# A change to a kernel

A Trainium2 kernel in raw Bass. Each change is traced through the code before it is run; then its result is given, and at the end why.

## The inputs

From the reference program:

~~~python
kernel_name = 'mk_adj_preln_d2_adj_r2_984c3d'
~~~

The reference program's inputs, by name, type and shape:

~~~text
x: float32 [32, 256, 128]
adj: float32 [256, 256]
L0_gnn_W1: float32 [256, 128]
L0_gnn_b1: float32 [256]
L0_gnn_g1: float32 [256]
L0_gnn_be1: float32 [256]
L0_gnn_W2: float32 [128, 256]
L0_gnn_b2: float32 [128]
L0_gnn_g2: float32 [128]
L0_gnn_be2: float32 [128]
L1_gnn_Wg0: float32 [128, 128]
L1_gnn_bg0: float32 [128]
L1_gnn_Wg1: float32 [128, 128]
L1_gnn_bg1: float32 [128]
L1_gnn_Wih: float32 [4, 512, 128]
L1_gnn_Whh: float32 [4, 512, 128]
L1_gnn_bih: float32 [4, 512]
L1_gnn_bhh: float32 [4, 512]
~~~

## The kernel

This version passes the check below. Parts that the changes do not touch are left out, as marked.

~~~python
import concourse.bass as bass
from concourse import mybir
from contextlib import ExitStack
F32 = mybir.dt.float32
F32R = mybir.dt.float32r
ALU = mybir.AluOpType
ACT = mybir.ActivationFunctionType
AX = mybir.AxisListType
P = 128
KIB = 1024
def gnn_lstm_kernel(nc, x, adj, W1, b1, g1, be1, W2, b2, g2, be2,
                    Wg0, bg0, Wg1, bg1, Wih, Whh, bih, bhh, out):
    B, N, D = x.shape
    TT = N // P
    HH = W1.shape[0] // P
    GB = 4
    NG = B // GB
    GC = GB * N
    BANK = 512
    CHUNKS = NG // 2
    CB = 2 * GB
    SKIP = Wih.shape[0]
# ... lines 23 to 25 left out
    R_B1, R_G1, R_BE1 = 0, HH, 2 * HH
# ... lines 27 to 29 left out
    R_BG = R_BHH + SKIP * GATES
    ROWS = R_BG + 2
    ctx = ExitStack()
    with ctx:
# ... lines 34 to 39 left out
        def at(name, shape, dt, offset):
            return nc.alloc_sbuf_tensor_at(name, shape, dt, offset=base + offset)
        NMAT = 2 * SKIP - 1
        SLOTS = 4
        AT_X, AT_Z, AT_Z2, AT_WL, AT_Y, AT_S, AT_R, AT_SMALL = (
            k * KIB for k in (0, 32, 96, 128, 156, 164, 180, 196))
        x_row = at("x_row", [P, B, TT, D], F32, AT_X)
        z1 = at("z1", [P, HH, NG, GC], F32, AT_Z)
        h_hi = at("h_hi", [P, CHUNKS, CB * N], F32R, AT_Z)
        h_lo = at("h_lo", [P, CHUNKS, CB * N], F32R, AT_Z + 32 * KIB)
        z2 = at("z2", [P, NG, GC], F32, AT_Z2)
        agg_hi = at("agg_hi", [P, 2, GC], F32R, AT_Z2)
        agg_lo = at("agg_lo", [P, 2, GC], F32R, AT_Z2 + 8 * KIB)
        ones = at("ones", [P, P], F32, AT_Z2 + 16 * KIB)
        ahat_hi = at("ahat_hi", [P, TT, N], F32R, AT_Z2 + 20 * KIB)
        ahat_lo = at("ahat_lo", [P, TT, N], F32R, AT_Z2 + 26 * KIB)
        raw_2 = at("raw_2", [P, HH * P], F32, AT_Z2 + 28 * KIB)
        raw_g = at("raw_g", [P, 2, D], F32, AT_Z2 + 29 * KIB)
        raw_v = at("raw_v", [ROWS, D], F32, AT_Z2 + 31 * KIB)
        normed2 = at("normed2", [P, 2, TT, GB, D], F32, AT_Z2)
        w1_hi = at("w1_hi", [P, HH, P], F32R, AT_Z2 + 22 * KIB)
        w1_lo = at("w1_lo", [P, HH, P], F32R, AT_Z2 + 23 * KIB)
        adj_t = at("adj_t", [P, TT, N], F32, AT_Z2 + 24 * KIB)
        mid_hi = at("mid_hi", [P, CHUNKS, BANK], F32R, AT_Z2)
        mid_lo = at("mid_lo", [P, CHUNKS, BANK], F32R, AT_Z2 + 8 * KIB)
        cell = at("cell", [P, CHUNKS, BANK], F32, AT_Z2 + 16 * KIB)
        sum_even = at("sum_even", [P, P, CB], F32, AT_Z2 + 24 * KIB)
        sum_odd = [at(f"sum_odd{k}", [P, P, CB], F32, offset)
                   for k, offset in enumerate((AT_Z2 + 28 * KIB, AT_R + 8 * KIB, AT_R + 12 * KIB))]
        wl_hi = at("wl_hi", [P, NMAT, GATES, P], F32R, AT_WL)
        wl_lo = at("wl_lo", [P, NMAT, GATES, P], F32R, AT_WL + NMAT * 2 * KIB)
        normed = at("normed", [P, 2, TT, GB, D], F32, AT_Y)
        y_col = at("y_col", [P, 2, GC], F32, AT_Y)
        s_hi = at("s_hi", [P, 2, GC], F32R, AT_S)
        s_lo = at("s_lo", [P, 2, GC], F32R, AT_S + 8 * KIB)
        r_t = at("r_t", [P, 2, GC], F32, AT_R)
        g_hi = at("g_hi", [P, 2, GC], F32R, AT_Z2 + 8 * KIB)
        g_lo = at("g_lo", [P, 2, GC], F32R, AT_R + 8 * KIB)
# ... lines 78 to 83 stand in the diff
        raw_1 = at("raw_1", [P, HH, D], F32, AT_Z + 52 * KIB)
        ahat_t = at("ahat_t", [P, TT, N], F32, AT_Z + 54 * KIB)
        lnst1 = at("lnst1", [P, CHUNKS, 2 * RG, 6], F32, AT_Z + 60 * KIB)
        lnt1 = at("lnt1", [P, CHUNKS, 6, 2 * RG], F32, AT_Z + 62 * KIB)
        w1_t = at("w1_t", [P, HH, P], F32, AT_Z + 56 * KIB)
        s_t = at("s_t", [P, 2, GC], F32, AT_S)
        adj_f = at("adj_f", [P, TT, N], F32, AT_S + 12 * KIB)
        agg_t = at("agg_t", [P, 2, GC], F32, AT_Z2)
        raw_l = at("raw_l", [P, NMAT, GATES, D], F32, AT_R)
        small = {"at": AT_SMALL}
        def sb(name, shape, dt=F32):
            t = at(name, shape, dt, small["at"])
            small["at"] += -(-row_bytes(shape) // 32) * 32
            return t
        ident = sb("ident", [P, P])
        ident_r = sb("ident_r", [P, P], F32R)
        adj_hi = sb("adj_hi", [P, TT, N], F32R)
        adj_lo = sb("adj_lo", [P, TT, N], F32R)
        wg_hi = sb("wg_hi", [P, P], F32R)
        wg_lo = sb("wg_lo", [P, P], F32R)
        wg_1 = sb("wg_1", [P, P])
        bias_rows = sb("bias_rows", [P, 2, N])
        vec = sb("vec", [P, ROWS])
        lbias = sb("lbias", [P, SKIP * GATES])
        mv = sb("mv", [P, 3, 2])
        sc_a = sb("sc_a", [P, 3])
        sh_a = sb("sh_a", [P, 3])
        deg = sb("deg", [P, 5, TT])
        bnt = sb("bnt", [P, 4, HH])
# ... lines 113 to 116 left out
        rstd1 = sb("rstd1", [P, CHUNKS, 2 * RG])
        shift1 = sb("shift1", [P, CHUNKS, 2 * RG])
        rstd = sb("rstd", [P, 2, RG])
        shift = sb("shift", [P, 2, RG])
        ps = ctx.enter_context(nc.psum_tensor("ps", [P, 8, BANK], F32))
        def both(first):
            return ps[:, first:first + 2, :].rearrange("p a c -> p (a c)")
        def sem(name):
            return ctx.enter_context(nc.semaphore(name))
        ld_adj, ld_w1, ld_w, ld_vec, ld_lstm = (sem(n) for n in ("ld_adj", "ld_w1", "ld_w", "ld_vec", "ld_lstm"))
        EARLY = 3
        LOADS = [(0, GB // 2), (GB // 2, GB // 2), (GB, GB)] + [(c * CB, CB) for c in range(1, CHUNKS)]
        ld_x = [sem(f"ld_x{n}") for n in range(len(LOADS))]
        BATCHES = [(g * GB, GB) for g in range(EARLY, 4)] + [(c * CB, CB) for c in range(2, CHUNKS)]
        FIRST_STATS = 2 * EARLY + len(BATCHES)
        FIRST_TILES = NG + EARLY
        FIRST_TAILS = NG - EARLY
        const_ready = sem("const_ready")
        adj_ps, adj_sb = sem("adj_ps"), sem("adj_sb")
        sums_ps = sem("sums_ps")
        scaled, ahat_ps = sem("scaled"), sem("ahat_ps")
        ahat_head, ahat_ready = sem("ahat_head"), sem("ahat_ready")
        w1_ps, w1_head, w1_ready = sem("w1_ps"), sem("w1_head"), sem("w1_ready")
        vec_ps, w2_ps, w2_sb = sem("vec_ps"), sem("w2_ps"), sem("w2_sb")
        early_ps, early_sb = sem("early_ps"), sem("early_sb")
        w1_whole, ahat_whole = sem("w1_whole"), sem("ahat_whole")
        rs_ps = sem("rs_ps")
        rs_read = sem("rs_read")
        whole_bank = sem("whole_bank")
        seeded_1, seeded_2 = sem("seeded_1"), sem("seeded_2")
        ident_ready = sem("ident_ready")
        wl_ps, wl_head, wl_done = sem("wl_ps"), sem("wl_head"), sem("wl_done")
        step = sem("step")
        pstep = sem("pstep")
        var_ready, root_ready = sem("var_ready"), sem("root_ready")
        st_ready, stat_ready = sem("st_ready"), sem("stat_ready")
# ... lines 153 to 158 stand in the diff
        y_ready, y_ps, x1_ready = sem("y_ready"), sem("y_ps"), sem("x1_ready")
        n_ready, n_head, n_tail = sem("n_ready"), sem("n_head"), sem("n_tail")
        agg2_ps, agg2_head, agg2_tail = (sem(n) for n in ("agg2_ps", "agg2_head", "agg2_tail"))
        r_ps, r_sb = sem("r_ps"), sem("r_sb")
        u_ps, u_head, u_tail = sem("u_ps"), sem("u_head"), sem("u_tail")
        h_ps, h_head, h_tail = sem("h_ps"), sem("h_head"), sem("h_tail")
        gates_ps = sem("gates_ps")
        gates_sb = sem("gates_sb")
        c_ready, tc_ready, h_done = sem("c_ready"), sem("tc_ready"), sem("h_done")
        even_ready, odd_ready = sem("even_ready"), sem("odd_ready")
        out_ps, row_ready = sem("out_ps"), sem("row_ready")
        out_done = sem("out_done")
        ACT_TILES = RG // 4
        def whole(g):
            return 2 * g + 2 if g < 2 else g + 3
        LSTM_BANK = {4: 3, 5: 0, 6: 1}
        HB = GB // 2
        def half_rows(v, h):
# ... lines 177 to 179 left out
        def batch_rows(first, graphs):
            return slice(first % CB // GB * RG, (first % CB + graphs) // GB * RG)
        def half_of_group(v, h):
            return half_tiles(v.rearrange("p (t b d) -> p t b d", t=TT, b=GB), h)
        STEPS = []
        for w in range(1, SKIP + 1):
            windows = N // w
            parts = -(-windows * CB // BANK)
            for part in range(parts):
                first, end = (-(-windows * k // parts) for k in (part, part + 1))
                for s in range(w):
                    STEPS.append((w, s, first, end - first))
# ... lines 192 to 216 left out
        UNIT, PIECE, ROW_BANK = {}, {}, {}
# ... lines 218 to 246 left out
        def cell_of(c, n):
            w, s, first, count = STEPS[n]
# ... lines 249 to 262 left out
        def _(sp):
            def load_x(n):
                first, graphs = LOADS[n]
                sp.dma_start(x_row[:, first:first + graphs, :, :],
                             x[first:first + graphs, :, :].rearrange("b (p t) d -> p b t d", t=TT)).then_inc(ld_x[n], 16)
# ... lines 268 to 273 left out
            sp.dma_start(raw_2[:, :], W2).then_inc(ld_w, 16)
# ... lines 275 to 280 left out
            for row, v in ((R_B1, b1), (R_G1, g1), (R_BE1, be1)):
                sp.dma_start(raw_v[row:row + HH, :], v.rearrange("(k p) -> k p", p=P)).then_inc(ld_vec, 16)
            for row, v in ((R_B2, b2), (R_G2, g2), (R_BE2, be2)):
                sp.dma_start(raw_v[row:row + 1, :], v.rearrange("(k p) -> k p", p=P)).then_inc(ld_vec, 16)
            for row, v in ((R_BG, bg0), (R_BG + 1, bg1)):
                sp.dma_start(raw_v[row:row + 1, :], v.rearrange("(k p) -> k p", p=P)).then_inc(ld_vec, 16)
            for row, v in ((R_BIH, bih), (R_BHH, bhh)):
                sp.dma_start(raw_v[row:row + SKIP * GATES, :], v.rearrange("w (q p) -> (w q) p", p=P)).then_inc(ld_vec, 16)
# ... lines 289 to 295 left out
        def _(pool):
            pool.memset(ident[:, :], 0.0).then_inc(const_ready, 1)
# ... lines 298 to 300 left out
            pool.memset(ones[:, :], 1.0).then_inc(const_ready, 1)
# ... lines 302 to 304 left out
            def link(instruction):
                links["value"] = links["value"] + 1
                instruction.then_inc(pstep, 1)
                pool.wait_ge(pstep, links["value"])
# ... lines 309 to 311 left out
            def layernorm_stats(n, stats, temps, rstd_, shift_, tiles):
# ... lines 313 to 327 left out
                pool.tensor_scalar(rstd_, half_r, 2.0, None, ALU.mult).then_inc(stat_ready, 1)
# ... lines 329 to 341 left out
            for g in range(EARLY):
                c, k = divmod(g, 2)
                rows = slice(k * RG, (k + 1) * RG)
                for h in range(2):
# ... lines 346 to 350 left out
                    pool.tensor_tensor(shift_, less_mean, root_, ALU.mult).then_inc(stat_ready, 1)
# ... lines 352 to 359 left out
            for n, (first, graphs) in enumerate(BATCHES):
                c, rows = first // CB, batch_rows(first, graphs)
                half_r, v4, less_mean2 = (lnt1[:, c, t, rows] for t in (2, 4, 5))
                pool.wait_ge(st_ready, 2 * EARLY + n + 1)
                link(pool.tensor_tensor(half_r, v4, powers[:, 0:v4.shape[-1]], ALU.pow))
                pool.tensor_tensor(shift1[:, c, rows], less_mean2, half_r, ALU.mult)
                pool.tensor_scalar(rstd1[:, c, rows], half_r, 2.0, None, ALU.mult).then_inc(stat_ready, 1)
                pool.wait_ge(stat_ready, 2 * EARLY + n + 1)
# ... lines 368 to 372 left out
            for g, h in ((g, h) for g in range(2) for h in range(2)):
# ... lines 374 to 377 left out
                pool.tensor_tensor(shift_, less_mean, root_, ALU.mult).then_inc(stat_ready, 1)
# ... lines 379 to 391 left out
        def _(pe):
# ... lines 393 to 415 left out
            def early_product(g):
                for c in range(2):
                    cols = slice(c * BANK, (c + 1) * BANK)
                    pe.wait_ge(early_sb, 2 * g + c + 1)
                    for hh in range(HH):
                        if g:
                            pe.wait_ge(z1_sb, 2 * (g - 1) + hh + 1)
# ... lines 423 to 426 left out
            def weights_1(g, hh, c):
                cols = slice(c * BANK, (c + 1) * BANK)
                return three(ps[:, 4 + 2 * hh + c, :], w1_hi[:, hh, :], w1_lo[:, hh, :],
                             agg_hi[:, g % 2, cols], agg_lo[:, g % 2, cols], True, True)
            def aggregate_1(g):
                pe.wait_ge(n_tail, g - EARLY + 1)
                if g - 2 < EARLY:
                    pe.wait_ge(early_sb, 2 * (g - 2) + 2)
                else:
                    pe.wait_ge(agg_tail, g - 2 - EARLY + 1)
                aggregate(g % 2, ahat_hi, ahat_lo, agg_ps)
            def first_product(g):
                pe.wait_ge(agg_tail, g - EARLY + 1)
                for hh in range(HH):
                    pe.wait_ge(z1_sb, 2 * (g - 1) + hh + 1)
                    for c in range(2):
                        last = weights_1(g, hh, c)
                    last.then_inc(z1_ps, 1)
            pe.wait_ge(const_ready, 3)
            pe.wait_ge(ld_adj, 16)
            for t in range(TT):
                for n in range(TT):
                    last = pe.matmul(ps[:, 7, t:t + 1], raw_a[:, n, t:N:TT], ones[:, 0:1], start=n == 0, stop=n == TT - 1)
            last.then_inc(sums_ps, 1)
            for m in range(TT):
                for n in range(TT):
                    last = pe.transpose(ps[:, 0, m * N + n * P:m * N + (n + 1) * P],
                                        raw_a[:, n, m:N:TT], ident[:, :])
            last.then_inc(adj_ps, 1)
            pe.wait_ge(scaled, 1)
            for m in range(TT):
                for n in range(TT):
                    last = pe.transpose(ps[:, 4 + m, n * P:(n + 1) * P],
                                        a_norm[:, n, m:N:TT], ident[:, :])
                last.then_inc(ahat_ps, 1)
            pe.wait_ge(ld_w1, 16)
            for k in range(HH):
                last = pe.transpose(ps[:, 6, k * P:(k + 1) * P], raw_1[:, k, :], ident[:, :])
            last.then_inc(w1_ps, 1)
            pe.wait_ge(ahat_whole, TT)
            pe.wait_ge(adj_sb, 1)
            early_aggregate(0)
            pe.wait_ge(w1_whole, 1)
            for g in range(1, EARLY):
                early_product(g - 1)
                early_aggregate(g)
            pe.wait_ge(ahat_ready, 1)
            pe.wait_ge(w1_ready, 1)
            aggregate_1(EARLY)
            early_product(EARLY - 1)
# ... lines 477 to 524 stand in the diff
                        last = pe.transpose(ps[:, bank + t, b * D:(b + 1) * D],
                                            y_col[:, k, b * N + t:(b + 1) * N:TT], ident[:, :])
                last.then_inc(y_ps, 1)
            for k, h in ((k, h) for k in range(2) for h in range(2)):
                pe.wait_ge(y_ready, 2 * k + h + 1)
                if (k, h) == (1, 1):
                    pe.wait_ge(wl_done, 5)
                for t in range(TT):
                    for b in range(HB):
                        first = (h * HB + b) * N + t
                        last = pe.transpose(ps[:, (4, 2)[k] + h, (t * HB + b) * D:(t * HB + b + 1) * D],
                                            y_col[:, k, first:first + N - t:TT], ident[:, :])
                last.then_inc(y_ps, 1)
            def first_aggregate(k, h):
                pe.wait_ge(n_act, FIRST_TILES + 2 * k + h + 1)
                pe.wait_ge(n_head, FIRST_TILES + 2 * k + h + 1)
                for b in range(h * HB, (h + 1) * HB):
                    for m in range(TT):
                        rows = slice((m * GB + b) * D, (m * GB + b + 1) * D)
                        last = pe.matmul(ps[:, 2 * k + h, (b % 2) * N:(b % 2 + 1) * N], s_t[:, k, rows], adj_f[:, m, :],
                                         start=m == 0 and b % 2 == 0, stop=m == TT - 1, skip_group_check=True)
# ... lines 546 to 557 left out
            def first_weights(i, k):
                pe.wait_ge(seeded_1, 2 * i + k + 1)
                for c in range(2):
                    pe.wait_ge(agg2_tail, 2 * (2 * i + k) + c + 1)
                    dst = ps[:, 4 + 2 * k + c, :]
                    cols = slice(c * BANK, (c + 1) * BANK)
                    three(dst, wg_hi[:, :], wg_lo[:, :], g_hi[:, k, cols], g_lo[:, k, cols],
                          False, True).then_inc(r_ps, 1)
            def second_weights(i, k, rows_of):
                if rows_of:
                    pe.wait_ge(x1_ready, whole(rows_of))
                for n in range(GB * TT):
                    if n % 4 == 0:
                        pe.wait_ge(r_sb, 2 * (2 * i + k) + n // 4 + 1)
                    cols = slice(n // TT * N + n % TT, (n // TT + 1) * N, TT)
# ... lines 573 to 576 left out
            def second_aggregate(i, k, graphs=range(GB)):
                pe.wait_ge(seeded_2, 2 * i + k + 1)
                for b in graphs:
                    if b % 2 == 0:
                        pe.wait_ge(u_tail, 2 * (2 * i + k) + b // 2 + 1)
                    for m in range(TT):
                        cols = slice(b * N + m * P, b * N + (m + 1) * P)
# ... lines 584 to 611 left out
            pe.wait_ge(z2_sb, 2 + NG)
# ... lines 613 to 617 left out
            pe.wait_ge(wl_done, NMAT)
# ... lines 619 to 639 left out
            def last_unit():
                c, n = final_unit
                w, s, first, count = STEPS[n]
# ... lines 643 to 657 left out
            def unit(c, n, within):
                w, s, first, count = STEPS[n]
                u = UNIT[c, n]
                cols = count * CB
                x_hi, x_lo = (seq(t, c, w, s, first, count) for t in (h_hi, h_lo))
                if w == 1:
                    pe.wait_ge(h_tail, 2 + (2 * c + 2 if u < 2 else NG))
                    if u == 1:
                        pe.wait_ge(h_tail, 2 + NG - 1)
# ... lines 667 to 716 left out
        def _(act):
            def normalise(dst, n, i, k, rstd_, shift_, tiles):
                for m in range(RG - tiles, RG):
                    t, b = divmod(m, GB)
                    last = act.activation(dst[:, k, t, b, :], x_row[:, i * CB + (k * GB + b), t, :], ACT.Identity,
                                          bias=shift_[:, m:m + 1], scale=rstd_[:, m:m + 1])
# ... lines 723 to 728 left out
            def rows_head(src, n, k):
                act.wait_ge(n_ready, n + 1)
                act.activation(s_hi[:, k, :], src[:, k, :, :, :].rearrange("p t b d -> p (t b d)"),
                               ACT.Relu).then_inc(n_head, 1)
            def early_rows(g, h):
# ... lines 734 to 738 left out
                for b in range(h * HB, (h + 1) * HB):
                    m = k * RG + GB + b
                    last = act.activation(normed[:, k, 1, b, :], x_row[:, g * GB + b, 1, :], ACT.Identity,
                                          bias=shift1[:, c, m:m + 1], scale=rstd1[:, c, m:m + 1])
                last.then_inc(n_act, 1)
            def early_rows_out(g, h):
# ... lines 745 to 749 left out
                act.activation(half_of_group(s_t[:, k, :], h), half_tiles(normed[:, k, :, :, :], h),
                               ACT.Relu).then_inc(n_head, 1)
            def early_aggregate_out(g, h):
                cols = slice(h * BANK, (h + 1) * BANK)
                act.wait_ge(early_ps, 2 * g + h + 1)
                act.activation(agg_t[:, g % 2, cols], ps[:, 2 * (g % 2) + h, :], ACT.Copy).then_inc(early_sb, 1)
            def aggregate_head(g):
                act.wait_ge(agg_ps, g - EARLY + 1)
                act.activation(agg_hi[:, g % 2, :], both(2 * (g % 2)), ACT.Copy).then_inc(agg_head, 1)
            def hidden(g):
                for hh in range(HH):
                    act.wait_ge(z1_ps, 2 * g + hh + 1)
                    act.activation(z1[:, hh, g, :], both(4 + 2 * hh), ACT.Copy).then_inc(z1_sb, 1)
            def next_rows_1(g):
                c, k = divmod(g, 2)
                batch = [n for n, (first, graphs) in enumerate(BATCHES) if first <= g * GB < first + graphs][0]
                act.wait_ge(stat_ready, 2 * EARLY + batch + 1)
                if g - 2 < EARLY:
                    act.wait_ge(n_head, 2 * (g - 2) + 2)
                else:
                    act.wait_ge(n_tail, g - 2 - EARLY + 1)
                rows = slice(k * RG, (k + 1) * RG)
                normalise(normed, EARLY + g, c, k, rstd1[:, c, rows], shift1[:, c, rows], ACT_TILES)
                if g - 2 < EARLY:
                    act.wait_ge(early_ps, 2 * (g - 2) + 2)
                else:
                    act.wait_ge(agg_ps, g - 2 - EARLY + 1)
                rows_head(normed, EARLY + g, k)
            act.wait_ge(adj_ps, 1)
            for m in range(TT):
                last = act.activation(adj_t[:, m, :].rearrange("p (j s) -> p s j", s=TT),
                                      ps[:, 0, m * N:(m + 1) * N].rearrange("p (s j) -> p s j", s=TT), ACT.Copy)
# ... lines 782 to 784 left out
            act.activation(ahat_t[:, 0, :].rearrange("p (j s) -> p s j", s=TT),
                           ps[:, 4, 0:N].rearrange("p (s j) -> p s j", s=TT), ACT.Identity,
                           scale=dinv[:, 0:1]).then_inc(ahat_whole, 1)
# ... lines 788 to 791 left out
            act.activation(w1_t[:, :, :].rearrange("p k c -> p (k c)"), ps[:, 6, 0:HH * P], ACT.Copy).then_inc(w1_whole, 1)
# ... lines 793 to 799 left out
            act.activation(w1_hi[:, :, :], w1_t[:, :, :], ACT.Copy).then_inc(w1_head, 1)
            act.wait_ge(ahat_whole, TT)
            act.activation(ahat_hi[:, :, :], ahat_t[:, :, :], ACT.Copy).then_inc(ahat_head, 1)
            for g in range(2, EARLY):
                hidden(g - 2)
                for h in range(2):
                    early_rows(g, h)
                    early_aggregate_out(g - 1, h)
                    early_rows_out(g, h)
            hidden(EARLY - 2)
            next_rows_1(EARLY)
            for h in range(2):
                early_aggregate_out(EARLY - 1, h)
            next_rows_1(EARLY + 1)
            for g in range(EARLY, NG):
                aggregate_head(g)
                if g == EARLY:
                    hidden(g - 1)
                if g + 2 < NG:
# ... lines 819 to 835 stand in the diff
            act.wait_ge(bn2_ready, 1)
            def batchnormed(i, k):
                act.wait_ge(y_ps, whole(2 * i + k - 2))
                if 2 * i + k == NG - 1:
                    act.wait_ge(z2_sb, 2 + NG)
                act.activation(y_col[:, k, :], z2[:, 2 * i + k, :], ACT.Identity,
                               bias=sh_a[:, 2:3], scale=sc_a[:, 2:3]).then_inc(y_ready, 1)
            def tanh_c(c, n):
                w, s, first, count = STEPS[n]
                u, cols = UNIT[c, n], count * CB
                act.wait_ge(c_ready, u + 1)
                act.activation(gate[:, u % SLOTS, 2, 0:cols], cell_of(c, n), ACT.Tanh).then_inc(tc_ready, 1)
            def last_gates_in(before):
                c, n = final_unit
                u, w = UNIT[c, n], STEPS[n][0]
                act.wait_ge(h_done, u - SLOTS + 1)
                g_ = gate[:, u % SLOTS, :, :]
                def taken(f, half):
                    act.wait_ge(gates_ps, gate_half_at(f, half))
                    col = (w - 1) * GATES + f
                    act.activation(g_[:, f, columns(half)], ps[:, half_bank(f, half), 0:BANK // 2],
                                   ACT.Tanh if f == 2 else ACT.Sigmoid,
                                   bias=lbias[:, col:col + 1]).then_inc(gates_sb, 1)
# ... lines 859 to 873 left out
            def gates_in(c, n, before):
                w, s, first, count = STEPS[n]
                cols, u = count * CB, UNIT[c, n]
                if u >= SLOTS:
                    act.wait_ge(h_done, u - SLOTS + 1)
                for f in gates_of(n):
                    act.wait_ge(gates_ps, GATE_AT[u, f])
                    col = (w - 1) * GATES + f
                    act.activation(gate[:, u % SLOTS, f, 0:cols], ps[:, bank_of(u, f), 0:cols],
                                   ACT.Tanh if f == 2 else ACT.Sigmoid,
                                   bias=lbias[:, col:col + 1]).then_inc(gates_sb, 1)
                    if f == 2 and before:
                        tanh_c(*before)
            def aggregated_head(i, k):
                act.wait_ge(agg2_ps, whole(2 * i + k))
                for c in range(2):
                    act.activation(g_hi[:, k, c * BANK:(c + 1) * BANK], ps[:, 2 * k + c, :], ACT.Copy).then_inc(agg2_head, 1)
            def first_aggregated_head(k, c):
                act.wait_ge(agg2_ps, 2 * k + c + 1)
                act.activation(g_hi[:, k, c * BANK:(c + 1) * BANK], ps[:, 2 * k + c, :], ACT.Copy).then_inc(agg2_head, 1)
            def first_weights_out(i, k):
                for c in range(2):
                    act.wait_ge(r_ps, 2 * (2 * i + k) + c + 1)
                    act.activation(r_t[:, k, c * BANK:(c + 1) * BANK], ps[:, 4 + 2 * k + c, :], ACT.Relu).then_inc(r_sb, 1)
            def seed(layer, k, done):
                act.activation(both(4 + 2 * k).rearrange("p (b t) -> p b t", b=GB),
                               bias_rows[:, layer, :].unsqueeze(1).broadcast_to((P, GB, N)), ACT.Copy).then_inc(done, 1)
# ... lines 901 to 909 left out
            def second_weights_head(i, k):
                for c in range(2):
                    act.wait_ge(u_ps, 2 * (2 * i + k) + c + 1)
                    act.activation(g_hi[:, k, c * BANK:(c + 1) * BANK], ps[:, 2 * k + c, :], ACT.Copy).then_inc(u_head, 1)
            def layers_head(i, k):
                act.wait_ge(h_ps, 2 * i + k + 1)
                act.activation(of_group(h_hi, i, k), by_node(4 + 2 * k), ACT.Relu).then_inc(h_head, 1)
# ... lines 917 to 947 left out
            def first_batchnormed(k, h):
                cols = slice(h * BANK, (h + 1) * BANK)
                act.activation(y_col[:, k, cols], z2[:, k, cols], ACT.Identity,
                               bias=sh_a[:, 2:3], scale=sc_a[:, 2:3]).then_inc(y_ready, 1)
            def first_rows(k, h):
# ... lines 953 to 955 left out
                for b in range(h * HB, (h + 1) * HB):
                    m = GB + b
                    last = act.activation(tiles[:, 1, b, :], x_row[:, k * GB + b, 1, :], ACT.Relu,
                                          bias=shift[:, k, m:m + 1], scale=rstd[:, k, m:m + 1])
                last.then_inc(n_act, 1)
                act.wait_ge(n_ready, FIRST_TILES + n + 1)
                act.activation(tiles[:, 0, h * HB:(h + 1) * HB, :], normed2[:, k, 0, h * HB:(h + 1) * HB, :],
                               ACT.Relu).then_inc(n_head, 1)
# ... lines 964 to 967 left out
            act.activation(z2[:, NG - 1, :], both(6), ACT.Copy).then_inc(z2_sb, 1)
# ... lines 969 to 998 left out
            for i in range(1, CHUNKS):
                graph_layers(i, i + 1 < CHUNKS, i + 3 < CHUNKS)
# ... lines 1001 to 1011 left out
        def _(dve):
            for s in (z2_sb, h_tail):
                dve.sem_inc(s, 2)
            links = {"value": 0}
            def link(instruction):
                links["value"] = links["value"] + 1
                instruction.then_inc(step, 1)
                dve.wait_ge(step, links["value"])
            def split(head, tail, src):
                link(dve.tensor_copy(head, src))
                return dve.tensor_tensor(tail, src, head.bitcast(F32), ALU.subtract)
            def rows_tail(src, n, k):
                dve.wait_ge(n_head, n + 1)
                dve.scalar_tensor_tensor(out=s_lo[:, k, :], in0=src[:, k, :, :, :].rearrange("p t b d -> p (t b d)"),
                                         scalar=0.0, in1=s_hi[:, k, :].bitcast(F32), op0=ALU.max,
                                         op1=ALU.subtract).then_inc(n_tail, 1)
            def row_stats(i, k):
                for t in range(TT):
                    for b in range(GB):
                        last = dve.bn_stats(lnst[:, k, t * GB + b, :], x_row[:, i * CB + (k * GB + b), t, :])
                last.then_inc(st_ready, 1)
            def batchnorm_affine(n, stats, first, width, rows, done):
                for k, s in enumerate(stats):
                    last = dve.bn_aggr(mv[:, first + k, :], s)
                link(last)
                mean, var = mv[:, first:first + width, 0], mv[:, first:first + width, 1]
# ... lines 1038 to 1049 stand in the diff
                    dve.scalar_tensor_tensor(out=shift_, in0=d, scalar=scale, in1=beta, op0=ALU.mult,
                                             op1=ALU.add).then_inc(done, 1)
                else:
                    link(dve.tensor_tensor(d, d, scale, ALU.mult))
                    dve.tensor_tensor(shift_, d, beta, ALU.add).then_inc(done, 1)
            def row_tiles(g, graphs):
                ready = [n for n, (first, count) in enumerate(LOADS) if first <= g * GB + graphs[0] < first + count][0]
                dve.wait_ge(ld_x[ready], 16)
                c, k = divmod(g, 2)
                for b in graphs:
                    for t in range(TT):
                        last = dve.bn_stats(lnst1[:, c, k * RG + t * GB + b, :], x_row[:, g * GB + b, t, :])
                return last
            def early_stats(g, h):
                link(row_tiles(g, range(h * HB, (h + 1) * HB)))
            def early_affine(g, h):
                c, k = divmod(g, 2)
                rows = slice(k * RG, (k + 1) * RG)
                for t in range(TT):
                    for b in range(h * HB, (h + 1) * HB):
                        last = dve.bn_aggr(first_mv[:, t * GB + b, :], lnst1[:, c, k * RG + t * GB + b, :])
                link(last)
                mean, var = (half_rows(first_mv[:, :, v], h) for v in range(2))
                dve.tensor_scalar(half_rows(lnt1[:, c, 5, rows], h), mean, -1.0, None, ALU.mult)
# ... lines 1074 to 1080 left out
            def batch_stats(n):
                first, graphs = BATCHES[n]
                for g in range(first // GB, (first + graphs) // GB):
                    last = row_tiles(g, range(GB))
                link(last)
                c, rows = first // CB, batch_rows(first, graphs)
# ... lines 1087 to 1091 left out
                link(dve.tensor_tensor(both_, stats[:, :, 2], stats[:, :, 5], ALU.add))
                dve.tensor_tensor(sq, diff, diff, ALU.mult)
                dve.tensor_scalar(less_mean2, mean2, -1.0, None, ALU.mult)
                link(dve.tensor_scalar(v4, both_, 4.0 / D, 4.0 * EPS, ALU.mult, ALU.add))
                dve.tensor_tensor(v4, v4, sq, ALU.add).then_inc(st_ready, 1)
            def aggregate_tail(g):
                dve.wait_ge(agg_head, g - EARLY + 1)
                dve.tensor_tensor(agg_lo[:, g % 2, :], both(2 * (g % 2)), agg_hi[:, g % 2, :].bitcast(F32),
                                  ALU.subtract).then_inc(agg_tail, 1)
            def hidden_stats(g):
                for hh in range(HH):
                    dve.wait_ge(z1_sb, 2 * g + hh + 1)
                    for c in range(2):
                        dve.bn_stats(st1[:, hh, 2 * g + c, :],
                                     z1[:, hh, g, c * BANK:(c + 1) * BANK]).then_inc(step, 1)
                        links["value"] = links["value"] + 1
# ... lines 1108 to 1111 left out
            for t in range(TT):
                last = dve.tensor_tensor(ahat_t[:, t, 0:P], raw_a[:, t, t:N:TT], ident[:, :], ALU.mult)
            link(last)
            link(dve.reduce_sum(diag, ahat_t[:, :, 0:P], axis=AX.X))
            link(dve.scalar_tensor_tensor(out=rest, in0=row, scalar=1.0, in1=diag, op0=ALU.add, op1=ALU.subtract))
# ... lines 1117 to 1121 left out
            for t in range(TT):
                block_ = raw_a[:, t, t:N:TT]
                last = dve.tensor_tensor(block_, block_, ident[:, :], ALU.add)
            link(last)
            dve.wait_ge(root_ready, 1)
            for t in range(TT):
                last = dve.tensor_scalar(a_norm[:, t, :], raw_a[:, t, :], dinv[:, t:t + 1], None, ALU.mult)
            last.then_inc(scaled, 1)
            early_stats(0, 1)
            dve.wait_ge(ahat_ps, 2)
            dve.tensor_scalar(ahat_t[:, 1, :].rearrange("p (j s) -> p s j", s=TT),
                              ps[:, 5, 0:N].rearrange("p (s j) -> p s j", s=TT), dinv[:, 1:2], None,
                              ALU.mult).then_inc(ahat_whole, 1)
            early_affine(0, 1)
            for g, h in [(g, h) for g in range(1, EARLY) for h in range(2)]:
                early_stats(g, h)
                early_affine(g, h)
            batch_stats(0)
            w1_parts()
            hidden_stats(0)
            batch_stats(1)
            hidden_stats(1)
# ... lines 1144 to 1159 stand in the diff
                                         ALU.mult)
            last.then_inc(rs_read, 1)
            dve.tensor_tensor(lbias[:, :], vec[:, R_BIH:R_BIH + SKIP * GATES], vec[:, R_BHH:R_BHH + SKIP * GATES], ALU.add)
            dve.tensor_copy(ident_r[:, :], ident[:, :])
            split(adj_hi[:, :, :], adj_lo[:, :, :], adj_t[:, :, :])
            dve.tensor_copy(adj_f[:, :, :], adj_t[:, :, :])
            dve.wait_ge(ld_w, 48)
            split(wg_hi[:, :], wg_lo[:, :], raw_g[:, 0, :])
            dve.tensor_copy(wg_1[:, :], raw_g[:, 1, :])
            def lstm_tail(n, bank):
                dve.wait_ge(wl_head, n + 1)
                dve.tensor_tensor(wl_lo[:, n, :, :].rearrange("p q c -> p (q c)"), bank,
                                  wl_hi[:, n, :, :].rearrange("p q c -> p (q c)").bitcast(F32),
                                  ALU.subtract).then_inc(wl_done, 1)
            def second_out(i, k):
                dve.wait_ge(z2_ps, 2 * i + k + 1)
                dve.tensor_copy(z2[:, 2 * i + k, :], both(4 + 2 * k)).then_inc(z2_sb, 1)
                dve.wait_ge(z2_sb, 2 + 2 * i + k + 1)
                for c in range(2):
                    dve.bn_stats(st2[:, 2 * (2 * i + k) + c, :],
                                 z2[:, 2 * i + k, c * BANK:(c + 1) * BANK]).then_inc(step, 1)
            with dve.Fori(0, CHUNKS - 1) as i:
# ... lines 1182 to 1184 left out
            lstm_tail(CHUNKS - 1, ps[:, CHUNKS - 1, :])
            second_out(CHUNKS - 1, 0)
            for c in range(2):
                dve.wait_ge(z2_ps, NG + c)
                dve.bn_stats(st2[:, 2 * NG - 2 + c, :], ps[:, 6 + c, :]).then_inc(last_stats, 1)
            links["value"] = links["value"] + NG * 2 - 2
            dve.wait_ge(step, links["value"])
            dve.wait_ge(last_stats, 2)
            batchnorm_affine(2, [st2[:, :, :]], HH, 1, (R_B2, R_G2, R_BE2), bn2_ready)
# ... lines 1194 to 1200 left out
            def first_half_group(k, h):
# ... lines 1202 to 1204 left out
                link(dve.tensor_tensor(rows, ps[:, (4, 2)[k] + h, :].rearrange("p (t b d) -> p t b d", t=TT, b=HB), rows, ALU.add))
# ... lines 1206 to 1216 left out
            def first_aggregated_tail(k, c):
                cols = slice(c * BANK, (c + 1) * BANK)
# ... lines 1219 to 1221 left out
            def aggregated_tail(i, k):
                for c in range(2):
                    cols = slice(c * BANK, (c + 1) * BANK)
# ... lines 1225 to 1227 left out
            def second_weights_tail(i, k):
                for c in range(2):
                    cols = slice(c * BANK, (c + 1) * BANK)
# ... lines 1231 to 1290 left out
            def count(instruction):
# ... lines 1292 to 1294 left out
            def result(c, n):
                w, s, first, count = STEPS[n]
                return gate[:, UNIT[c, n] % SLOTS, 3, 0:count * CB]
            def h_product(c, n):
# ... lines 1299 to 1301 left out
                if n == LAST:
                    odd = sum_odd[c % 3][:, 1:P:2, :]
                    dve.tensor_tensor(odd, o_.rearrange("p (t b) -> p t b", b=CB), tc_.rearrange("p (t b) -> p t b", b=CB),
                                      ALU.mult).then_inc(h_done, 1)
                    return None
                return count(dve.tensor_tensor(o_, o_, tc_, ALU.mult))
            def h_parts(c, n):
                w, s, first, windows = STEPS[n]
# ... lines 1310 to 1343 left out
            def last_unit(before):
# ... lines 1345 to 1361 left out
                def half_product(half):
                    dve.wait_ge(tc_ready, u + 1 + half)
                    odd = sum_odd[c % 3][:, 1:P:2, half * GB:(half + 1) * GB]
                    dve.tensor_tensor(odd, of_gate(3, half), of_gate(2, half),
                                      ALU.mult).then_inc(h_done, 1)
# ... lines 1367 to 1379 left out
            for kind, *which in ORDER:
# ... lines 1381 to 1387 left out
                w, s, first, windows = STEPS[n]
                cols, u = windows * CB, UNIT[c, n]
# ... lines 1390 to 1397 left out
                if s == 0:
                    dve.tensor_tensor(c_, i_, g_, ALU.mult).then_inc(c_ready, 1)
# ... lines 1400 to 1436 left out
~~~

## The check

Each version is built for the chip and then run in the instruction-level simulator with its race detector on. The run must end, and the outputs must be finite and agree with the reference within bounds. A version can fail by a data race, a semaphore race, a deadlock, NaN or inf, wrong values, a read of memory that it has not written, or a refusal by the build. The simulator fills memory that was never written with NaN and refuses most reads of bytes that still belong to an earlier tile.

## Change 1, to the kernel above

~~~diff
--- before.py
+++ after.py
@@ -78,6 +78,7 @@
         gate = at("gate", [P, SLOTS, GATES, BANK], F32, AT_Y)
         st1 = at("st1", [P, HH, 2 * NG, 6], F32, AT_R + 15 * KIB)
         st2 = at("st2", [P, 2 * NG, 6], F32, AT_Y)
+        st_f = at("st_f", [P, HH, 5, 6], F32, AT_Y + 9 * KIB)
         w2_t = at("w2_t", [P, HH, P], F32, AT_R + 14 * KIB)
         raw_a = at("raw_a", [P, TT, N], F32, AT_Z + 48 * KIB)
         a_norm = at("a_norm", [P, TT, N], F32, AT_Z + 50 * KIB)
@@ -153,6 +154,7 @@
         n_act = sem("n_act")
         agg_ps, agg_head, agg_tail = (sem(n) for n in ("agg_ps", "agg_head", "agg_tail"))
         z1_ps, z1_sb = sem("z1_ps"), sem("z1_sb")
+        last_ps, last_read, vec_read = sem("last_ps"), sem("last_read"), sem("vec_read")
         bn1_ready, bn2_ready = sem("bn1_ready"), sem("bn2_ready")
         hid_ready, z2_ps, z2_sb = sem("hid_ready"), sem("z2_ps"), sem("z2_sb")
         last_stats = sem("last_stats")
@@ -477,48 +479,64 @@
             for g in range(EARLY, NG - 1):
                 aggregate_1(g + 1)
                 first_product(g)
-            first_product(NG - 1)
+            pe.wait_ge(agg_tail, NG - 1 - EARLY)
             pe.wait_ge(ld_vec, 16 * 10)
-            pe.wait_ge(z1_sb, 2 * NG)
-            pe.transpose(ps[:, 5, 0:ROWS], raw_v[:, :], ident[0:ROWS, 0:ROWS]).then_inc(vec_ps, 1)
+            pe.transpose(ps[:, 1, 0:ROWS], raw_v[:, :], ident[0:ROWS, 0:ROWS]).then_inc(vec_ps, 1)
             pe.wait_ge(ld_w, 48)
             for k in range(HH):
-                last = pe.transpose(ps[:, 6, k * P:(k + 1) * P], raw_2[:, k * P:(k + 1) * P], ident[:, :])
+                last = pe.transpose(ps[:, 1, P + k * P:P + (k + 1) * P], raw_2[:, k * P:(k + 1) * P], ident[:, :])
             last.then_inc(w2_ps, 1)
-            for m in range(TT):
-                last = pe.matmul(ps[:, 7, 0:N], ones[:, :], adj_t[:, m, :], start=m == 0, stop=m == TT - 1)
-            last.then_inc(rs_ps, 1)
-            def transpose_lstm(first, count):
-                for n in range(first, first + count):
+            pe.wait_ge(agg_tail, NG - EARLY)
+            for hh in range(HH):
+                pe.wait_ge(z1_sb, 2 * (NG - 2) + hh + 1)
+                for c in range(2):
+                    weights_1(NG - 1, hh, c).then_inc(last_ps, 1)
+            def transpose_lstm(matrices):
+                for n in matrices:
                     for q in range(GATES):
                         last = pe.transpose(ps[:, LSTM_BANK.get(n, n), q * P:(q + 1) * P], raw_l[:, n, q, :], ident[:, :])
                     last.then_inc(wl_ps, 1)
             pe.wait_ge(ld_lstm, 16 * NMAT)
-            transpose_lstm(0, 4)
+            transpose_lstm((0, 2, 3))
+            pe.wait_ge(vec_read, 1)
             pe.wait_ge(w2_sb, 1)
-            pe.wait_ge(rs_read, 1)
+            transpose_lstm((1,))
+            pe.wait_ge(z1_sb, 2 * NG)
+            pe.wait_ge(last_read, 2 * HH)
+            for m in range(TT):
+                last = pe.matmul(ps[:, 7, 0:N], ones[:, :], adj_t[:, m, :], start=m == 0, stop=m == TT - 1)
+            last.then_inc(rs_ps, 1)
             def second_product(i, k):
                 pe.wait_ge(z2_sb, 2 * i + k + 1)
                 for hh in range(HH):
-                    pe.wait_ge(hid_ready, HH * (2 * i + k) + hh + 1)
+                    pe.wait_ge(hid_ready, HH * (2 * i + k) + hh + 2)
                     for c in range(2):
                         last = pe.matmul(ps[:, 4 + 2 * k + c, :], w2_t[:, hh, :],
                                          z1[:, hh, 2 * i + k, c * BANK:(c + 1) * BANK],
                                          start=hh == 0, stop=hh == HH - 1, skip_group_check=True)
                 last.then_inc(z2_ps, 1)
-            with pe.Fori(0, CHUNKS - 1) as i:
+            pe.wait_ge(z2_sb, 1)
+            for hh in range(HH):
+                for c in range(2):
+                    pe.wait_ge(hid_ready, c + 1 if hh == 0 else HH + 1)
+                    last = pe.matmul(ps[:, 4 + c, :], w2_t[:, hh, :], z1[:, hh, 0, c * BANK:(c + 1) * BANK],
+                                     start=hh == 0, stop=hh == HH - 1, skip_group_check=True)
+            last.then_inc(z2_ps, 1)
+            pe.wait_ge(rs_read, 1)
+            second_product(0, 1)
+            with pe.Fori(1, CHUNKS - 1) as i:
                 for k in range(2):
                     second_product(i, k)
             second_product(CHUNKS - 1, 0)
             pe.wait_ge(z2_sb, NG)
-            pe.wait_ge(hid_ready, HH * NG)
+            pe.wait_ge(hid_ready, HH * NG + 1)
             for c in range(2):
                 for hh in range(HH):
                     last = pe.matmul(ps[:, 6 + c, :], w2_t[:, hh, :], z1[:, hh, NG - 1, c * BANK:(c + 1) * BANK],
                                      start=hh == 0, stop=hh == HH - 1, skip_group_check=True)
                 last.then_inc(z2_ps, 1)
             pe.wait_ge(wl_done, 4)
-            transpose_lstm(4, NMAT - 4)
+            transpose_lstm(range(4, NMAT))
             def rows_again(k, bank):
                 for t in range(TT):
                     for b in range(GB):
@@ -819,17 +837,27 @@
                     next_rows_1(g + 2)
                 if g > EARLY:
                     hidden(g - 1)
-            hidden(NG - 1)
+            for hh in range(HH):
+                act.wait_ge(last_read, 2 * hh + 2)
+                act.activation(z1[:, hh, NG - 1, :], both(4 + 2 * hh), ACT.Copy).then_inc(z1_sb, 1)
             def lstm_head(n, bank):
-                act.wait_ge(wl_ps, n + 1)
+                act.wait_ge(wl_ps, max(n + 1, CHUNKS))
                 act.activation(wl_hi[:, n, :, :].rearrange("p q c -> p (q c)"), bank, ACT.Copy).then_inc(wl_head, 1)
+            def hidden_relu(g, hh, cols):
+                v = z1[:, hh, g, cols]
+                act.activation(v, v, ACT.Relu, bias=sh_a[:, hh:hh + 1], scale=sc_a[:, hh:hh + 1]).then_inc(hid_ready, 1)
             act.wait_ge(bn1_ready, 1)
-            with act.Fori(0, CHUNKS) as i:
+            for c in range(2):
+                hidden_relu(0, 0, slice(c * BANK, (c + 1) * BANK))
+            hidden_relu(0, 1, slice(0, GC))
+            for hh in range(HH):
+                hidden_relu(1, hh, slice(0, GC))
+            lstm_head(0, ps[:, 0, :])
+            act.wait_ge(z1_sb, 2 * NG)
+            for i in range(1, CHUNKS):
                 for k in range(2):
                     for hh in range(HH):
-                        v = z1[:, hh, 2 * i + k, :]
-                        act.activation(v, v, ACT.Relu, bias=sh_a[:, hh:hh + 1],
-                                       scale=sc_a[:, hh:hh + 1]).then_inc(hid_ready, 1)
+                        hidden_relu(2 * i + k, hh, slice(0, GC))
                 lstm_head(i, ps[:, i, :])
             for n in range(CHUNKS, NMAT):
                 lstm_head(n, ps[:, LSTM_BANK[n], :])
@@ -1038,12 +1066,11 @@
                 v, root, mu, d = (bnt[:, t, 0:width] for t in range(4))
                 scale, shift_ = sc_a[:, first:first + width], sh_a[:, first:first + width]
                 dve.tensor_scalar(v, var, EPS, None, ALU.add).then_inc(var_ready, 1)
-                if n == 1:
-                    dve.wait_ge(vec_ps, 1)
-                    link(dve.tensor_copy(vec[:, :], ps[:, 5, 0:ROWS]))
                 bias, gamma, beta = (vec[:, r:r + width] for r in rows)
                 link(dve.tensor_tensor(mu, mean, bias, ALU.add))
                 link(dve.tensor_tensor(d, bias, mu, ALU.subtract))
+                if n == 1:
+                    dve.tensor_copy(w2_t[:, :, :], ps[:, 1, P:P + HH * P].rearrange("p (k c) -> p k c", k=HH)).then_inc(w2_sb, 1)
                 dve.wait_ge(root_ready, n + 1)
                 link(dve.tensor_tensor(scale, root, gamma, ALU.mult))
                 if width == 1:
@@ -1144,16 +1171,37 @@
             rows_tail(normed, EARLY + EARLY, EARLY % 2)
             batch_stats(2)
             rows_tail(normed, EARLY + EARLY + 1, (EARLY + 1) % 2)
-            for g in range(EARLY, NG):
+            for g in range(EARLY, NG - 1):
                 aggregate_tail(g)
                 if g + 2 < NG:
                     rows_tail(normed, EARLY + g + 2, g % 2)
                 hidden_stats(g - 1)
-            hidden_stats(NG - 1)
             dve.wait_ge(step, links["value"])
-            batchnorm_affine(1, [st1[:, hh, :, :] for hh in range(HH)], 0, HH, (R_B1, R_G1, R_BE1), bn1_ready)
+            count = (NG - 2) * GC / 2
+            for part in (0, 3):
+                last = dve.memset(st_f[:, :, 0, part:part + 1], count)
+            for hh in range(HH):
+                last = dve.bn_aggr(mv[:, hh, :], st1[:, hh, 0:2 * (NG - 2), :])
+            link(last)
+            for part in (1, 4):
+                dve.tensor_copy(st_f[:, :, 0, part:part + 1], mv[:, 0:HH, 0:1])
+                last = dve.tensor_scalar(st_f[:, :, 0, part + 1:part + 2], mv[:, 0:HH, 1:2], count, None, ALU.mult)
+            link(last)
+            dve.wait_ge(vec_ps, 1)
             dve.wait_ge(w2_ps, 1)
-            dve.tensor_copy(w2_t[:, :, :], ps[:, 6, 0:HH * P].rearrange("p (k c) -> p k c", k=HH)).then_inc(w2_sb, 1)
+            dve.tensor_copy(vec[:, :], ps[:, 1, 0:ROWS]).then_inc(vec_read, 1)
+            dve.wait_ge(vec_read, 1)
+            aggregate_tail(NG - 1)
+            for hh in range(HH):
+                dve.wait_ge(z1_sb, 2 * (NG - 2) + hh + 1)
+                for c in range(2):
+                    dve.bn_stats(st_f[:, hh, 1 + c, :], z1[:, hh, NG - 2, c * BANK:(c + 1) * BANK])
+            for hh in range(HH):
+                for c in range(2):
+                    dve.wait_ge(last_ps, 2 * hh + c + 1)
+                    dve.bn_stats(st_f[:, hh, 3 + c, :], ps[:, 4 + 2 * hh + c, :]).then_inc(last_read, 1)
+            dve.wait_ge(last_read, 2 * HH)
+            batchnorm_affine(1, [st_f[:, hh, :, :] for hh in range(HH)], 0, HH, (R_B1, R_G1, R_BE1), bn1_ready)
             dve.wait_ge(rs_ps, 1)
             for layer in range(2):
                 last = dve.tensor_scalar(bias_rows[:, layer, :], ps[:, 7, 0:N], vec[:, R_BG + layer:R_BG + layer + 1], None,
~~~

### Trace

1. Hunks in order.
 - `st_f` [P,HH,5,6] F32 is added at AT_Y + 9 KiB.
 - Semaphores `last_ps`, `last_read` and `vec_read` are added.
 - PE: the vec and W2 transposes move to bank 1. The last product signals `last_ps`. LSTM transposes run in order 0,2,3,1. The rs matmul moves later. Second product 0 is unrolled and the `hid_ready` counts are raised by one.
 - ACT: the last hidden copy waits `last_read`. The relu loop is unrolled with group 0, hh 0 in halves. `lstm_head` waits at least CHUNKS.
 - DVE `batchnorm_affine`: the vec copy leaves and the `w2_t` copy enters.
 - DVE main: statistics of groups 0..5 are folded into one record; groups 6 and 7 are added, group 7 from PSUM.

2. Sizes. z1 fills AT_Z..AT_Z2 (64 KiB) with HH*NG*4 KiB, and z2 fills 32 KiB with NG*4 KiB. So NG=8, HH=2, CHUNKS=4, GC=1024, N=256, TT=2, EARLY=3. `wl_hi`/`wl_lo` take 28 KiB, so NMAT=7.

3. Does `st_f` lie on live bytes? It covers 240 bytes from 165 KiB. `s_hi` starts at 164 KiB with 4 KiB per k, so `st_f` lies inside `s_hi[:,0,:]`. The last k=0 user is group 6. `st_f` is first written after `aggregate_tail(6)`, which waits `agg_head` 4. ACT raised that after `agg_ps` 4, which follows PE's aggregate of group 6. The DVE reader, `rows_tail` of group 6, had raised the `n_tail` that PE awaited. Group 7 uses k=1 at 168 KiB. `adj_f` begins at 176 KiB; `s_t` and `gate` return after bn2. The overlay is ordered.

4. Bank 1. Its last use is aggregate(6), in banks 0 and 1. PE waits `agg_tail, NG-1-EARLY` = 4, the increment of group 6, and ACT's read precedes DVE's. The vec transpose takes columns 0:ROWS, W2 takes 128:384. DVE waits both `vec_ps` and `w2_ps` before reading, so PE is not writing the bank then. PE's next write there, matrix 1, waits `vec_read` 1 and `w2_sb` 1. Both DVE reads are covered.

5. Is there a cycle around PE's earlier waits? DVE reaches its `vec_ps` wait after `hidden_stats(5)`, which needs z1_sb 12. PE needs `agg_tail` 4 and z1_sb 12 for `first_product(6)`, neither of which comes after that point of DVE. ACT at g=7 does `aggregate_head(7)` on `agg_ps` 5, which PE issued before `first_product(6)`, then `hidden(6)` on `z1_ps` 14. DVE then copies vec and runs `aggregate_tail(7)` on `agg_head` 5. PE goes on at `agg_tail` 5. The order closes. Some SP lines before the vec loads are left out; no printed line ties them to product 7.

6. Last product, banks 4..7. PE waits z1_sb 13 and 14 before overwriting banks 4+2hh, so ACT's copies of group 6 have finished. `last_ps` counts 1..4 in `three` order; DVE reads bank 4+2hh+c at 2hh+c+1. ACT reads banks 4,5 at `last_read` 2 while DVE may read 6,7, and banks 6,7 at 4. No bank is shared. The rs matmul into bank 7 waits z1_sb 16 and `last_read` 4.

7. Statistics. Is the hand-made record in the right layout? `batch_stats` uses fields 2 and 5 scaled by 1/D as variance, so these are sums of squared deviations, with counts at 0 and 3. Here count = 6*1024/2 = 3072 in 0 and 3, the mean in 1 and 4, var*3072 in 2 and 5. That represents 6144 elements. Records 1..2 are group 6, 3..4 group 7: five, all written. Records are now unequal, so the result needs count-weighted `bn_aggr`; the Trainium skill does not say how it weights, but carrying counts in the record is the purpose of those fields.

8. DVE ordering. `link(last)` separates `bn_aggr` from the reads of `mv` and again the record writes. The group 6 `bn_stats` carry no increment; the later `last_read` 4 wait comes from later instructions of a strict FIFO queue, the form `link(last)` uses throughout. `vec` is waited through `vec_read` before use. `mv` is rewritten only after its linked readers.

9. Names. `count = ...` shares the DVE function's scope with the later `def count(instruction)`. The number is used at once, the def rebinds it before later calls, and `row_tiles` has its own comprehension name. No clash.

10. `w2_t` is copied after `w2_ps`, before `root_ready`, into 194..195 KiB; `raw_l` ends at 194 and `st1` starts at 195. The copy is unlinked, but `w2_sb` is its consumer's wait. The reads of `sc_a` and `sh_a` follow `bn1_ready` as before.

11. `hid_ready` count. Group 0 gives 1,2 (halves) and 3; group 1 gives 4,5; groups 2..7 end at 17. PE waits for group 0: 1, 2, then HH+1=3. `second_product` waits 2g+hh+2: g=1 gives 4,5; g=4 gives 10,11; the last wait is HH*NG+1=17. All match.

12. Second product 0 uses banks 4,5: ACT has finished (z1_sb 16), DVE too (`last_read` 4). hh outer, c inner, with start on hh=0, gives each bank its own start. `rs_read` is needed only for bank 7, and is waited before `second_product(0, 1)`. Fori(1,3) covers groups 2..5, then 6 and 7 follow. z2_sb waits g+1 with the initial 2 free the banks of g-2.

13. z2 overlays. z2[0] lies on `agg_hi[0]`, z2[4] on `ones`, z2[6] on `adj_t`. Each write follows a `z2_ps` that PE raises after product 7 and the rs matmul. DVE's own reads of `adj_t`, in `split` and in the `adj_f` copy, are covered by the `link` in the next `split`, before `second_out`. Ordered.

14. ACT relu. Is z1[7] written before its relu? `act.wait_ge(z1_sb, 2 * NG)` closes that. z1[0..6] are covered by DVE's z1_sb waits before `bn1_ready`.

15. LSTM. With order 0,2,3,1 count 2 does not show matrix 1 transposed, so `max(n + 1, CHUNKS)` waits 4 for n=0..3. Banks 0,2,3 are free by `agg_tail` 5. PE reaches count 4 without awaiting a relu, so ACT's `lstm_head(0)` before group 2 blocks nothing. `wl_head` still rises 0..6 in order; matrices 4..6 wait `wl_done` 4.

16. Operands: `memset`, copy and scalar on [P,2,1] SBUF views are ordinary DVE forms; `bn_stats` from one PSUM bank of 512 already occurs for z2.

17. Weighing. No ordering fault stands. The riskiest accesses are `st_f` over `s_hi[:,0,:]`, closed by the `agg_head` wait in `aggregate_tail(6)`, and bank 1's reuse, closed by `pe.wait_ge(vec_read, 1)` and `pe.wait_ge(w2_sb, 1)`. The residual doubts are unequal counts in `bn_aggr` and unprinted SP lines. The forecast is a pass.

Verdict before the run: it passes the check (chance of passing: 85 in 100).

### Result

The version passed the check.

## Why change 1 passed

A near version failed with a data race:

~~~text
PsumBankConflict: PSUM bank conflict (core 0): DVE READ(ps) and the earlier PE WRITE(ps) both use PSUM bank 1, partitions 0-31, and nothing orders them: the earlier instruction is PE instruction #221 and engine DVE is only synchronized with PE instructions through #219.
Prior Instruction I-759 :  PE Matmult out=[dt.float32@ps_set+768:[[4096, 128], [1, 128]]] in=[dt.float32@ident_98_set:[[128, 128], [1, 128]], dt.float32@raw_2_59_set+128:[[256, 128], [1, 128]]] start_tensor_calc=True stop_tensor_calc=True is_transpose=True tile_size=(128, 128) tile_position=(0, 0)  update:S[w2_ps]++1
[cut]
~~~

From that version to this one:

~~~diff
--- before.py
+++ after.py
@@ -1071,5 +1071,4 @@
                 link(dve.tensor_tensor(d, bias, mu, ALU.subtract))
                 if n == 1:
-                    dve.wait_ge(w2_ps, 1)
                     dve.tensor_copy(w2_t[:, :, :], ps[:, 1, P:P + HH * P].rearrange("p (k c) -> p k c", k=HH)).then_inc(w2_sb, 1)
                 dve.wait_ge(root_ready, n + 1)
@@ -1190,4 +1189,5 @@
             link(last)
             dve.wait_ge(vec_ps, 1)
+            dve.wait_ge(w2_ps, 1)
             dve.tensor_copy(vec[:, :], ps[:, 1, 0:ROWS]).then_inc(vec_read, 1)
             dve.wait_ge(vec_read, 1)
~~~

The easiest place to break was PSUM bank 1, where the change puts both the `raw_v` transpose (columns from 0) and the W2 transposes (columns from `P`). PE issues them back to back, with only `pe.wait_ge(ld_w, 48)` between. Disjoint columns give no safety: the Trainium skill states that two engines on one bank and 32-partition quadrant collide whatever the bytes.

DVE must therefore not read `vec` until the W2 transposes have completed. `dve.wait_ge(w2_ps, 1)`, placed before `dve.tensor_copy(vec[:, :], ps[:, 1, 0:ROWS])`, ensures that; its increment sits on the last transpose.

The near version waited for `vec_ps` alone there and for `w2_ps` only inside `batchnorm_affine`. Its message shows DVE synchronized through PE #219 while PE #221, the `raw_2_59_set+128` transpose that updates `w2_ps`, writes `ps_set+768`, column 256 of bank 1. The DVE instruction is not named; it is likely the `vec` copy, since the `w2_t` copy followed the wait.

In the other direction, PE writes matrix 1 into bank 1 only after `pe.wait_ge(vec_read, 1)` and `pe.wait_ge(w2_sb, 1)`, so both DVE reads are over.

The trace in hindsight. The forecast was right. Step 4 decided it: DVE waits for "both `vec_ps` and `w2_ps` before reading", so PE is not writing bank 1, and the later write is held by `vec_read` and `w2_sb`.

Step 5 left open the SP lines that are left out, and step 7 inferred count weighting in `bn_aggr` without a stated rule. The pass settles both for the simulator: the run ended and the values agreed. The chip's `bn_aggr` weighting was not run.

To carry over. When a change packs results signalled by separate semaphores into one PSUM bank, check that the first read by another engine waits for every matmul or transpose writing that bank's quadrants, not only for the columns it reads, unless that write itself waits for the read.
